# A change to a kernel

A Trainium2 kernel in Tile for eight cores. Each change is traced through the code before it is run; then its result is given, and at the end why.

## The inputs

From the reference program:

~~~python
kernel_name = 'mk_seq_preln_d1_jaxref_r8_dd3721'
_drawn_inputs = setup_float32
def setup_float32(seed: int=0):
    np.random.seed(seed)
    _w = jnp.asarray
    def _L0_attn_setup():
        import jax, jax.numpy as jnp
        import numpy as np
        B, L, D_IN, D_OUT, H, WIN = (1, 256, 128, 128, 16, 64)
        D_H = D_OUT // H
        key = jax.random.key(0)
        ks = jax.random.split(key, 5)
        s = 0.02
        return {'x': jax.random.normal(ks[0], (B, L, D_IN), dtype=jnp.float32), 'Wq': jax.random.normal(ks[1], (D_IN, D_OUT), dtype=jnp.float32) * s, 'Wk': jax.random.normal(ks[2], (D_IN, D_OUT), dtype=jnp.float32) * s, 'Wv': jax.random.normal(ks[3], (D_IN, D_OUT), dtype=jnp.float32) * s, 'Wo': jax.random.normal(ks[4], (D_OUT, D_IN), dtype=jnp.float32) * s}
    _L0_attn_in = _L0_attn_setup()
    def _L0_ffn_setup():
        import jax, jax.numpy as jnp
        import numpy as np
        TOP_K = 2
        CAPACITY_FACTOR = 1.0
        key = jax.random.key(0)
        ks = jax.random.split(key, 4)
        sl, bs, hs, ffn, E = (256, 8, 128, 512, 8)
        x = jax.random.normal(ks[0], (sl, bs, hs), dtype=jnp.float32)
        w_router = jax.random.normal(ks[1], (hs, E), dtype=jnp.float32) * 0.02
        w1 = jax.random.normal(ks[2], (E, hs, ffn), dtype=jnp.float32) * 0.02
        w2 = jax.random.normal(ks[3], (E, ffn, hs), dtype=jnp.float32) * 0.02
        bias = jnp.zeros((1, 1, hs), dtype=jnp.float32)
        return {'x': x, 'w_router': w_router, 'w1': w1, 'w2': w2, 'bias': bias}
    _L0_ffn_in = _L0_ffn_setup()
    _d = {'L0_attn_x': _L0_attn_in['x'], 'L0_attn_Wq': _L0_attn_in['Wq'], 'L0_attn_Wk': _L0_attn_in['Wk'], 'L0_attn_Wv': _L0_attn_in['Wv'], 'L0_attn_Wo': _L0_attn_in['Wo'], 'L0_ffn_w_router': _L0_ffn_in['w_router'], 'L0_ffn_w1': _L0_ffn_in['w1'], 'L0_ffn_w2': _L0_ffn_in['w2'], 'L0_ffn_bias': _L0_ffn_in['bias']}
    _x0 = _d['L0_attn_x']
    _d['L0_attn_x'] = jax.random.normal(jax.random.fold_in(jax.random.key(0), 1), (8, 1024, 128), dtype=_x0.dtype)
    del _x0
    return _d
def setup_float32(seed=0):
    import zlib
    import numpy as np
    out = dict(_drawn_inputs(seed))
    spreads = {'L0_ffn_bias': (0.0, 0.1)}
    factors = {'L0_attn_Wq': 8.0,
     'L0_attn_Wk': 8.0,
     'L0_attn_Wv': 8.0,
     'L0_attn_Wo': 7.971,
     'L0_ffn_w_router': 5.303,
     'L0_ffn_w1': 4.756,
     'L0_ffn_w2': 4.689}
    for name, (base, spread) in spreads.items():
        noise = np.random.default_rng([zlib.crc32(name.encode()), seed]).standard_normal(out[name].shape)
        drawn = base * np.exp(spread * noise) if base else spread * noise
        out[name] = jnp.asarray(drawn.astype(out[name].dtype))
    for name, factor in factors.items():
        out[name] = (out[name] * factor).astype(out[name].dtype)
    return out
def setup_inputs():
    return {k: jnp.asarray(v).astype(jnp.bfloat16) for k, v in setup_float32(0).items()}
~~~

## The kernel

This version passes the check below. Lines that stand in the diff are not repeated here, as marked.

~~~python
import ml_dtypes
import numpy as np
import concourse.bass as bass
from concourse import mybir
F32 = mybir.dt.float32
BF16 = mybir.dt.bfloat16
F16 = mybir.dt.float16
ALU = mybir.AluOpType
AF = mybir.ActivationFunctionType
AX = mybir.AxisListType
CORES = ("core_a", "core_b", "hbm")
SSCALE = 2.0**-16
def input_shard_spec():
    return {"L0_attn_x": (CORES, None, None)}
def _consts():
    p = np.arange(128)
    s = p // 32
    i = p % 32
    ident = np.eye(128)
    selT = (i[:, None] == i[None, :]).astype(np.float32)
    c = np.arange(96)
    age = c[None, :] - i[:, None]
    tri = np.where((age >= 0) & (age < 64), 0.0, -30000.0)
    tri4 = np.tile(tri, (1, 4))
    hm = np.repeat(((p // 8) % 4)[:, None] == np.arange(4)[None, :], 32, axis=1)
    vm = np.repeat(s[:, None] == np.arange(4)[None, :], 8, axis=1)
    ca = np.concatenate([ident, selT, tri4, hm, vm], 1).astype(np.float16)
    iota = np.tile((1000 + np.tile(np.arange(64), 8))[None, :], (128, 1))
    lstrict = (p[:, None] < p[None, :]).astype(np.float32)
    cb = np.concatenate([lstrict, iota], 1).astype(np.float16)
    tb = np.tile(-1e-6 * np.arange(8), (128, 2))
    cf = tb.astype(np.float32)
    sones = (((np.arange(32) // 8)[None, :] == s[:, None]) * SSCALE).astype(ml_dtypes.bfloat16)
    lt = np.repeat((np.arange(8)[None, :] < np.arange(8)[:, None]), 8, axis=1)
    return ca, cb, cf, sones, lt.astype(np.float32)
def kernel(tc, ins, outs):
    nc = tc.nc
    x, out = ins["L0_attn_x"], outs[0]
    pid = nc.sync.partition_id()
    ca_d, cb_d, cf_d, so_d, lt_d = [nc.inline_tensor(a, name=f"cst{k}") for k, a in enumerate(_consts())]
    Q = range(4)
    with (
        tc.tile_pool(name="w", bufs=1) as wp,
        tc.tile_pool(name="act", bufs=1) as ap,
        tc.tile_pool(name="tmp", bufs=2) as tp,
        tc.tile_pool(name="psb", bufs=2, space=bass.MemoryType.PSUM) as pb,
        tc.tile_pool(name="psa", bufs=2, space=bass.MemoryType.PSUM) as pa,
        tc.tile_pool(name="pss", bufs=2, space=bass.MemoryType.PSUM) as pss,
    ):
        big = lambda: pb.tile([128, 2, 512], F32, name="big")
        accb = lambda: pa.tile([128, 512], F32, name="accb")
        sm = lambda: pss.tile([128, 512], F32, name="sm")
        sm16 = lambda: pss.tile([128, 1024], F16, name="sm16", tag="sm")
        xv = x[0].rearrange("(q p c) d -> p q c d", q=4, c=2)
        xs = [ap.tile([128, 2, 128], BF16, name=f"xs{q}") for q in Q]
        ca = wp.tile([128, 800], F16, name="ca")
        cf = wp.tile([128, 16], F32, name="cf")
        cb = wp.tile([128, 640], F16, name="cb")
        sones = wp.tile([128, 32], BF16, name="sones")
        wqkv = [wp.tile([128, 128], BF16, name=f"wqkv{k}") for k in range(4)]
        wr = wp.tile([128, 8], BF16, name="wr")
        bias = wp.tile([128, 128], BF16, name="bias")
        lt = wp.tile([128, 64], F32, name="lt")
        w1 = wp.tile([128, 8, 512], BF16, name="w1")
        w2 = wp.tile([128, 8, 4, 128], BF16, name="w2")
        nc.sync.dma_start(out=xs[0][:], in_=xv[:, 0])
        nc.scalar.dma_start(out=ca[:, 0:128], in_=ca_d[:, 0:128])
        nc.sync.dma_start(out=xs[1][:], in_=xv[:, 1])
        nc.scalar.dma_start(out=wqkv[0][:], in_=ins["L0_attn_Wq"][:, :])
        nc.sync.dma_start(out=wqkv[1][:], in_=ins["L0_attn_Wk"][:, :])
        nc.scalar.preload_act_table_set("natural_log_exp_and_others")
        nc.sync.dma_start(out=wqkv[2][:], in_=ins["L0_attn_Wv"][:, :])
        nc.sync.dma_start(out=ca[:, 128:800], in_=ca_d[:, 128:800])
        nc.sync.dma_start(out=xs[2][:], in_=xv[:, 2])
        nc.sync.dma_start(out=xs[3][:], in_=xv[:, 3])
        nc.sync.dma_start(out=sones[:], in_=so_d[:, :])
        nc.sync.dma_start(out=wqkv[3][:], in_=ins["L0_attn_Wo"][:, :])
        nc.sync.dma_start(out=wr[:], in_=ins["L0_ffn_w_router"][:, :])
        nc.sync.dma_start(out=cf[:], in_=cf_d[:, :])
        nc.sync.dma_start(out=cb[:], in_=cb_d[:, :])
        nc.sync.dma_start(out=bias[:], in_=ins["L0_ffn_bias"][0].broadcast_to([128, 128]))
        nc.sync.dma_start(out=lt[:], in_=lt_d[bass.ds(pid, 1), :].broadcast_to([128, 64]))
        for e2 in range(2):
            es = slice(4 * e2, 4 * e2 + 4)
            nc.sync.dma_start(out=w1[:, es], in_=ins["L0_ffn_w1"][es].rearrange("e h f -> h e f"))
        for e2 in range(2):
            es = slice(4 * e2, 4 * e2 + 4)
            nc.sync.dma_start(out=w2[:, es], in_=ins["L0_ffn_w2"][es].rearrange("e (f c) h -> f e c h", c=4))
        ident, selT, tri4 = ca[:, 0:128], ca[:, 128:256], ca[:, 256:640]
        hm = ca[:, 640:768].rearrange("p (s i) -> p s i", s=4)
        vm = ca[:, 768:800].rearrange("p (s d) -> p s d", s=4)
        lstrict, iota = cb[:, 0:128], cb[:, 128:640]
        ones = wp.tile([128, 128], F16, name="ones")
        mhalf = wp.tile([128, 2], F32, name="mhalf")
        nc.gpsimd.memset(mhalf[:], -0.5)
# ... lines 96 to 251 stand in the diff
                nc.vector.max(out=m8[:, q, c], in_=lg[:, q, c])
# ... lines 253 to 265 stand in the diff
            )
# ... lines 267 to 281 stand in the diff
                    rv, lstrict, sel[:, :, c : c + 1].broadcast_to(sh), start=(c == 0), stop=False, skip_group_check=True
                )
            nc.tensor.matmul(rv[:, :, 1], ident, sel[:, :, 0], start=False, stop=False, skip_group_check=True)
            for q in range(3):
                for c in range(2):
                    nc.tensor.matmul(
                        rps[:, 16 * (q + 1) : 64], ones[:],
# ... lines 289 to 305 stand in the diff
            nc.vector.reciprocal(out=se[:], in_=se[:])
# ... lines 307 to 313 stand in the diff
            nc.vector.tensor_reduce(out=base[:], in_=cm[:].rearrange("p r e -> p e r"), axis=AX.X, op=ALU.add)
            rk = tp.tile([128, 8, 8], F32, name="rk")
            nc.vector.tensor_tensor(
                out=rk[:], in0=rks[:].rearrange("p (a e) -> p a e", e=8),
                in1=base[:].unsqueeze(1).broadcast_to([128, 8, 8]), op=ALU.add,
            )
            nc.vector.scalar_tensor_tensor(
                out=W16[:].rearrange("p q c e -> p (q c) e"), in0=rk[:], scalar=2047.5, in1=ex[:],
                op0=ALU.is_lt, op1=ALU.mult,
# ... lines 323 to 361 stand in the diff
                    nc.tensor.matmul(
                        ps[64 * c : 64 * c + 64, e : e + 1], OH[q][:, c, e], W16[:, q, c, e : e + 1],
                        start=True, stop=True,
# ... lines 365 to 387 stand in the diff
                out=mine[q][:].rearrange("p (c d) -> p c d", c=2), in0=ops[:, :, 0:128], in1=x2[q][:], op=ALU.add
            )
        def ship(q, cc, sem):
            inc = cc.remote_dma_broadcast_einops(every[q][:], mine[q][:], remote_sem=sem, repeat="R p f -> S p R f")
            cc.wait_inc(sem, inc, acquire=[every[q][:]])
# ... lines 393 to 418 stand in the diff
~~~

## The check

Each version is built for the chip and then run in the instruction-level simulator with its race detector on. The run must end, and the outputs must be finite and agree with the reference within bounds. A version can fail by a data race, a semaphore race, a deadlock, NaN or inf, wrong values, a read of memory that it has not written, or a refusal by the build. The simulator fills memory that was never written with NaN and refuses most reads of bytes that still belong to an earlier tile. Tile gives a tile its slot at its first write; tiles of one tag take their slots in the order in which the code first writes them, while other ready work may be reordered; a deadlock over slots is found when the kernel is built. The race detector takes semaphore waits and drains, with what follows from them, as order. Queue order serves between TensorE's matmuls and transposes, except in the row-tile case below; on another engine it does not order a compute instruction's write after an earlier compute instruction's read, whatever the distance. It also counts as data races, when nothing orders them, two engines on one PSUM bank and 32-partition quadrant, reads included; two matmuls from different row tiles of one tiling mode into one bank and quadrant; and two Pool instructions in which different Q7 cores both read or both write the same 16 partitions, the cores being counted from each operand's start partition. A wait on an engine's compute instruction covers its earlier compute instructions. Most reads of SBUF or PSUM bytes last written under another tensor's name are refused, padding included.

## Change 1, to the kernel above

~~~diff
--- before.py
+++ after.py
@@ -96,156 +96,177 @@
         eps = wp.tile([128, 1], F32, name="eps")
         nc.vector.memset(eps[:], 1e-5)
         nc.vector.memset(ones[:], 1.0)
-        def layernorm(src, dst, on_act):
-            st = tp.tile([128, 2, 6], F32, name="st")
-            mv = tp.tile([128, 2, 2], F32, name="mv")
+        def bn(src):
+            st = tp.tile([128, 2, 6], F32, name="st", bufs=4)
+            mv = tp.tile([128, 2, 2], F32, name="mv", bufs=8)
             for c in range(2):
                 nc.vector.bn_stats(out=st[:, c], in_=src[:, c])
+            for c in range(2):
                 nc.vector.bn_aggr(out=mv[:, c], in_=st[:, c])
-            rstd = tp.tile([128, 2], F32, name="rstd")
-            if on_act:
-                nc.scalar.activation(rstd[:], mv[:, :, 1], AF.Ln, bias=eps[:])
-                nc.scalar.activation(rstd[:], rstd[:], AF.Exp, scale=-0.5)
-            else:
-                nc.gpsimd.tensor_scalar(out=rstd[:], in0=mv[:, :, 1], scalar1=1e-5, scalar2=None, op0=ALU.add)
-                nc.gpsimd.tensor_tensor(out=rstd[:], in0=rstd[:], in1=mhalf[:], op=ALU.pow)
+            return mv
+        def rstd_act(mv):
+            r = tp.tile([128, 2], F32, name="rstd", bufs=8)
+            nc.scalar.activation(r[:], mv[:, :, 1], AF.Ln, bias=eps[:])
+            nc.scalar.activation(r[:], r[:], AF.Exp, scale=-0.5)
+            return r
+        def rstd_pool(mv):
+            r = tp.tile([128, 2], F32, name="rstd", bufs=8)
+            nc.gpsimd.tensor_scalar(out=r[:], in0=mv[:, :, 1], scalar1=1e-5, scalar2=None, op0=ALU.add)
+            nc.gpsimd.tensor_tensor(out=r[:], in0=r[:], in1=mhalf[:], op=ALU.pow)
+            return r
+        def normalize(src, dst, mv, r):
             for c in range(2):
                 nc.vector.tensor_scalar(
-                    out=dst[:, c], in0=src[:, c], scalar1=mv[:, c, 0:1], scalar2=rstd[:, c : c + 1],
+                    out=dst[:, c], in0=src[:, c], scalar1=mv[:, c, 0:1], scalar2=r[:, c : c + 1],
                     op0=ALU.subtract, op1=ALU.mult,
                 )
         qT = [ap.tile([128, 320], F16, name=f"qT{q}") for q in Q]
         kx = [ap.tile([128, 8, 4, 32], F16, name=f"kx{q}") for q in Q]
         vx = [ap.tile([128, 8, 4, 4, 8], F16, name=f"vx{q}") for q in Q]
+        kT = [ap.tile([128, 256], F16, name=f"kT{q}") for q in Q]
+        vc = [ap.tile([128, 8, 4, 8], F16, name=f"vc{q}") for q in Q]
+        xnT = [ap.tile([128, 256], F16, name=f"xnT{q}") for q in Q]
         nc.gpsimd.memset(qT[3][:, 256:320], 0.0)
-        def head(q):
-            xn = tp.tile([128, 2, 128], F16, name="xn")
-            layernorm(xs[q], xn, True)
-            xt_ps = sm16()
-            for c in range(2):
-                nc.tensor.transpose(xt_ps[:, c * 128 : (c + 1) * 128], xn[:, c], ident)
-            xnT = tp.tile([128, 256], F16, name="xnT")
+        S = {}
+        def h_bn(q):
+            S["mv", q] = bn(xs[q])
+            S["r", q] = rstd_act(S["mv", q])
+        def h_norm(q):
+            xn = tp.tile([128, 2, 128], F16, name="xn", bufs=3)
+            normalize(xs[q], xn, S["mv", q], S["r", q])
+            ps = sm16()
+            for c in range(2):
+                nc.tensor.transpose(ps[:, c * 128 : (c + 1) * 128], xn[:, c], ident)
+            S["hps", q] = ps
+        def h_qk(q):
             nc.vector.tensor_copy(
-                out=xnT[:].rearrange("p (t c) -> p c t", c=2),
-                in_=xt_ps[:, 0:256].rearrange("p (c t) -> p c t", c=2),
+                out=xnT[q][:].rearrange("p (t c) -> p c t", c=2),
+                in_=S["hps", q][:, 0:256].rearrange("p (c t) -> p c t", c=2),
             )
             ps = sm()
-            nc.tensor.matmul(ps[:, 0:256], wqkv[0][:], xnT[:], start=True, stop=True)
-            nc.tensor.matmul(ps[:, 256:512], wqkv[1][:], xnT[:], start=True, stop=True)
-            kT = tp.tile([128, 256], F16, name="kT")
+            nc.tensor.matmul(ps[:, 0:256], wqkv[0][:], xnT[q][:], start=True, stop=True)
+            nc.tensor.matmul(ps[:, 256:512], wqkv[1][:], xnT[q][:], start=True, stop=True)
+            nc.scalar.copy(kT[q][:], ps[:, 256:512])
             nc.scalar.copy(qT[q][:, 0:256], ps[:, 0:256])
-            nc.scalar.copy(kT[:], ps[:, 256:512])
             if q:
                 nc.gpsimd.tensor_copy(out=qT[q - 1][:, 256:320], in_=qT[q][:, 0:64])
-            nc.vector.tensor_tensor(
-                out=kx[q][:], in0=kT[:].rearrange("p (b i) -> p b i", i=32).unsqueeze(2).broadcast_to([128, 8, 4, 32]),
+        def h_kx(q):
+            nc.vector.tensor_tensor(
+                out=kx[q][:],
+                in0=kT[q][:].rearrange("p (b i) -> p b i", i=32).unsqueeze(2).broadcast_to([128, 8, 4, 32]),
                 in1=hm.unsqueeze(1).broadcast_to([128, 8, 4, 32]), op=ALU.mult,
             )
+        def h_v(q):
             ps = sm()
             for b in range(8):
                 for s in range(4):
                     nc.tensor.matmul(
-                        ps[32 * s : 32 * s + 32, 32 * b : 32 * b + 32], xnT[:, 32 * b : 32 * b + 32],
+                        ps[32 * s : 32 * s + 32, 32 * b : 32 * b + 32], xnT[q][:, 32 * b : 32 * b + 32],
                         wqkv[2][:].rearrange("p (g s d) -> p g s d", g=4, s=4)[:, :, s], start=True, stop=True,
                     )
-            vc = tp.tile([128, 8, 4, 8], F16, name="vc")
-            nc.scalar.copy(vc[:].rearrange("p b g d -> p (b g d)"), ps[:, 0:256])
+            nc.scalar.copy(vc[q][:].rearrange("p b g d -> p (b g d)"), ps[:, 0:256])
+        def h_vx(q):
             sh = [128, 32, 4, 8]
             nc.vector.tensor_tensor(
                 out=vx[q][:].rearrange("p b g s d -> p (b g) s d"),
-                in0=vc[:].rearrange("p b g d -> p (b g) d").unsqueeze(2).broadcast_to(sh),
+                in0=vc[q][:].rearrange("p b g d -> p (b g) d").unsqueeze(2).broadcast_to(sh),
                 in1=vm.unsqueeze(1).broadcast_to(sh), op=ALU.mult,
             )
         acc = [None] * 4
         first = [0] * 4
         tri2 = tri4.rearrange("p (j k c) -> p j k c", j=4, k=3)[:, :, 0:3:2]
-        def attn(q):
-            for u in range(2):
-                if q + u == 0:
-                    acc[0] = accb()
-                if u == 1 and q < 3:
-                    acc[q + 1] = accb()
-                ps = [big(), big()]
+        quads = [slice(32 * g, 32 * g + 32) for g in range(4)]
+        def sc(G):
+            q, u = divmod(G, 2)
+            ps = [big(), big()]
+            for g in range(4):
+                nc.tensor.matmul(
+                    ps[g // 2][:, g % 2, 0:384].rearrange("p (j k c) -> p j k c", j=4, k=3)[:, :, 0:3:2],
+                    selT[quads[g]], tri2[quads[g]], start=True, stop=False, skip_group_check=True,
+                )
+            for j in range(4):
+                b = 4 * u + j
                 for g in range(4):
-                    r = slice(32 * g, 32 * g + 32)
-                    nc.tensor.matmul(
-                        ps[g // 2][:, g % 2, 0:384].rearrange("p (j k c) -> p j k c", j=4, k=3)[:, :, 0:3:2],
-                        selT[r], tri2[r], start=True, stop=False, skip_group_check=True,
-                    )
-                for j in range(4):
-                    b = 4 * u + j
-                    for g in range(4):
-                        r = slice(32 * g, 32 * g + 32)
-                        nc.tensor.matmul(
-                            ps[g // 2][:, g % 2, j * 96 : (j + 1) * 96], kx[q][r, b].rearrange("p s i -> p (s i)"),
-                            qT[q][r, b * 32 : b * 32 + 96], start=False, stop=True, skip_group_check=True,
-                        )
-                Ps = []
-                for gp in range(2):
-                    P = tp.tile([128, 2, 384], BF16, name="P", bufs=6)
-                    nc.scalar.activation(P[:], ps[gp][:, :, 0:384], AF.Exp, scale=8.0**-0.5)
-                    Ps.append(P)
-                for j in range(4):
-                    b = 4 * u + j
-                    gb = 8 * q + b
-                    for qq in (q, q + 1):
-                        lo, hi = max(32 * gb, 256 * qq), min(32 * gb + 96, 256 * qq + 256)
-                        if lo >= hi or qq > 3:
-                            continue
-                        for k in range(2):
-                            for g in range(4):
-                                r = slice(32 * g, 32 * g + 32)
-                                lhsT = vx[q][:, b, g].rearrange("p s d -> p (s d)") if k == 0 else sones[:]
-                                oo = k * 256 - 256 * qq
-                                nc.tensor.matmul(
-                                    acc[qq][r, lo + oo : hi + oo], lhsT,
-                                    Ps[g // 2][:, g % 2, j * 96 + lo - 32 * gb : j * 96 + hi - 32 * gb],
-                                    start=(first[qq] < 4), stop=False, skip_group_check=True,
-                                )
-                                first[qq] += 1
-        order = mybir.DependencyInfo(mybir.DependencyClass.NoSync, mybir.DependencyReason.DATA)
-        pre_gelu = []
+                    nc.tensor.matmul(
+                        ps[g // 2][:, g % 2, j * 96 : (j + 1) * 96], kx[q][quads[g], b].rearrange("p s i -> p (s i)"),
+                        qT[q][quads[g], b * 32 : b * 32 + 96], start=False, stop=True, skip_group_check=True,
+                    )
+            Ps = []
+            for gp in range(2):
+                P = tp.tile([128, 2, 384], BF16, name="P", bufs=6)
+                nc.scalar.activation(P[:], ps[gp][:, :, 0:384], AF.Exp, scale=8.0**-0.5)
+                Ps.append(P)
+            S["P", G] = Ps
+        def pv(G):
+            q, u = divmod(G, 2)
+            Ps = S["P", G]
+            if G == 0:
+                acc[0] = accb()
+            if u == 1 and q < 3:
+                acc[q + 1] = accb()
+            for j in range(4):
+                b = 4 * u + j
+                gb = 8 * q + b
+                for qq in (q, q + 1):
+                    lo, hi = max(32 * gb, 256 * qq), min(32 * gb + 96, 256 * qq + 256)
+                    if lo >= hi or qq > 3:
+                        continue
+                    for k in range(2):
+                        for g in range(4):
+                            lhsT = vx[q][:, b, g].rearrange("p s d -> p (s d)") if k == 0 else sones[:]
+                            oo = k * 256 - 256 * qq
+                            nc.tensor.matmul(
+                                acc[qq][quads[g], lo + oo : hi + oo], lhsT,
+                                Ps[g // 2][:, g % 2, j * 96 + lo - 32 * gb : j * 96 + hi - 32 * gb],
+                                start=(first[qq] < 4), stop=False, skip_group_check=True,
+                            )
+                            first[qq] += 1
         x2 = [ap.tile([128, 2, 128], F32, name=f"x2{q}") for q in Q]
         xf = [ap.tile([128, 2, 128], F16, name=f"xf{q}") for q in Q]
         sel = ap.tile([128, 4, 2, 8], F16, name="sel")
         lg = ap.tile([128, 4, 2, 8], F32, name="lg")
         m8 = ap.tile([128, 4, 2, 8], F32, name="m8")
         OH = [ap.tile([128, 2, 8, 64], F16, name=f"OH{q}") for q in Q]
-        def post(q):
+        def p_ctx(q):
             ls = tp.tile([128, 256], F32, name="ls")
             nc.scalar.activation(ls[:], acc[q][:, 256:512], AF.Ln)
-            last_exp = nc.scalar.activation(ls[:], ls[:], AF.Exp, scale=-1.0)
-            if q == 3:
-                pre = nc.scalar.preload_act_table_set("gelu_apprx_tanh_and_others")
-                tc.add_manual_dep(pre.ins, last_exp.ins.name, order, reason="table order")
-                pre_gelu.append(pre.ins.name)
-            ctx = tp.tile([128, 256], F16, name="ctx")
+            nc.scalar.activation(ls[:], ls[:], AF.Exp, scale=-1.0)
+            ctx = ap.tile([128, 256], F16, name=f"ctx{q}")
             nc.vector.scalar_tensor_tensor(
                 out=ctx[:], in0=acc[q][:, 0:256], scalar=SSCALE, in1=ls[:], op0=ALU.mult, op1=ALU.mult
             )
+            S["ctx", q] = ctx
+        def p_res(q):
             ps = sm()
+            S["pps", q] = ps
             for c in range(2):
                 nc.tensor.matmul(
-                    ps[:, c * 128 : c * 128 + 128], ctx[:].rearrange("p (t c) -> p c t", c=2)[:, c], wqkv[3][:],
+                    ps[:, c * 128 : c * 128 + 128], S["ctx", q][:].rearrange("p (t c) -> p c t", c=2)[:, c], wqkv[3][:],
                     start=True, stop=True,
                 )
             nc.vector.tensor_tensor(
                 out=x2[q][:], in0=ps[:, 0:256].rearrange("p (c d) -> p c d", c=2), in1=xs[q][:], op=ALU.add
             )
-            layernorm(x2[q], xf[q], False)
+            S["mv2", q] = bn(x2[q])
+            S["r2", q] = rstd_pool(S["mv2", q])
+        def p_norm(q):
+            normalize(x2[q], xf[q], S["mv2", q], S["r2", q])
             nc.gpsimd.tensor_tensor(
                 out=x2[q][:], in0=x2[q][:], in1=bias[:].unsqueeze(1).broadcast_to([128, 2, 128]), op=ALU.add
             )
-            xt_ps = ps[:, 256:384].bitcast(F16)
+            xt_ps = S["pps", q][:, 256:384].bitcast(F16)
             for c in range(2):
                 nc.tensor.transpose(xt_ps[:, c * 128 : (c + 1) * 128], xf[q][:, c], ident)
+        def p_rt(q):
+            ps = S["pps", q]
             xfT = tp.tile([128, 256], F16, name="xfT")
-            nc.vector.tensor_copy(out=xfT[:], in_=xt_ps[:, 0:256])
-            ps = ps[:, 384:512]
-            for c in range(2):
-                nc.tensor.matmul(ps[:, c * 8 : c * 8 + 8], xfT[:, c * 128 : (c + 1) * 128], wr[:], start=True, stop=True)
-            nc.vector.tensor_tensor(
-                out=lg[:, q], in0=ps[:, 0:16].rearrange("p (c e) -> p c e", c=2),
+            nc.vector.tensor_copy(out=xfT[:], in_=ps[:, 256:384].bitcast(F16))
+            for c in range(2):
+                nc.tensor.matmul(
+                    ps[:, 384 + c * 8 : 392 + c * 8], xfT[:, c * 128 : (c + 1) * 128], wr[:], start=True, stop=True
+                )
+            nc.vector.tensor_tensor(
+                out=lg[:, q], in0=ps[:, 384:400].rearrange("p (c e) -> p c e", c=2),
                 in1=cf[:].rearrange("p (c e) -> p c e", c=2), op=ALU.add,
             )
             for c in range(2):
@@ -253,13 +274,19 @@
             nc.vector.tensor_tensor(
                 out=sel[:, q], in0=lg[:, q], in1=m8[:, q, :, 1:2].broadcast_to([128, 2, 8]), op=ALU.is_ge
             )
-            ps = ps[:, 64:128]
-            nc.tensor.matmul(ps[:, 0:16], lstrict, sel[:, q].rearrange("p c e -> p (c e)"), start=True, stop=True)
-            qv = tp.tile([128, 2, 8], F16, name="qv")
+            nc.tensor.matmul(
+                ps[:, 448:464], lstrict, sel[:, q].rearrange("p c e -> p (c e)"), start=True, stop=True
+            )
+        def p_qv(q):
+            ps = S["pps", q]
+            qv = tp.tile([128, 2, 8], F16, name="qv", bufs=4)
+            S["qv", q] = qv
             nc.vector.scalar_tensor_tensor(
-                out=qv[:], in0=sel[:, q], scalar=1000.0, in1=ps[:, 0:16].rearrange("p (c e) -> p c e", c=2),
+                out=qv[:], in0=sel[:, q], scalar=1000.0, in1=ps[:, 448:464].rearrange("p (c e) -> p c e", c=2),
                 op0=ALU.mult, op1=ALU.add,
             )
+        def p_oh(q):
+            qv = S["qv", q]
             nc.vector.tensor_tensor(
                 out=OH[q][:], in0=qv[:].unsqueeze(3).broadcast_to([128, 2, 8, 64]),
                 in1=iota.rearrange("p (e j) -> p e j", e=8).unsqueeze(1).broadcast_to([128, 2, 8, 64]), op=ALU.is_equal,
@@ -267,15 +294,17 @@
         W16 = ap.tile([128, 4, 2, 8], F16, name="W16")
         ct = ap.tile([128, 8], F32, name="ct")
         cts = ap.tile([128, 8, 8], F32, name="cts")
-        def ranks(cc, recv):
+        rks = ap.tile([128, 64], F32, name="rks")
+        ex = ap.tile([128, 8, 8], F32, name="rex")
+        def r_send(cc, recv):
             sh = [128, 4, 2, 8]
             cps = sm()
             nc.tensor.matmul(cps[:, 0:64], ones[:], sel[:].rearrange("p q c e -> p (q c e)"), start=True, stop=True)
             nc.vector.tensor_reduce(
                 out=ct[:], in_=cps[:, 0:64].rearrange("p (a e) -> p e a", e=8), axis=AX.X, op=ALU.add
             )
-            inc = cc.remote_dma_broadcast_einops(cts[:], ct[:], remote_sem=recv, repeat="R p f -> S p R f")
-            rps = cps[:, 128:192]
+            S["inc"] = cc.remote_dma_broadcast_einops(cts[:], ct[:], remote_sem=recv, repeat="R p f -> S p R f")
+            rps = sm()
             rv = rps[:, 0:64].rearrange("p (q c e) -> p q c e", q=4, c=2)
             for c in range(2):
                 nc.tensor.matmul(
@@ -289,17 +318,16 @@
                         sel[:, q, c : c + 1].broadcast_to([128, 2 * (3 - q), 8]),
                         start=False, stop=False, skip_group_check=True,
                     )
-            rks = ap.tile([128, 64], F32, name="rks")
             nc.vector.tensor_copy(out=rks[:], in_=rps[:, 0:64])
+        def r_soft():
             l3 = lg[:].rearrange("p q c e -> p (q c) e")
             m3 = m8[:].rearrange("p q c e -> p (q c) e")
             d = tp.tile([128, 8, 8], F32, name="rd")
             nc.vector.tensor_tensor(out=d[:], in0=l3, in1=m3[:, :, 0:1].broadcast_to([128, 8, 8]), op=ALU.subtract)
             t = tp.tile([128, 8, 8], F32, name="rt")
-            nc.scalar.activation(t[:], d[:], AF.Tanh, scale=0.5)
+            tanh = nc.scalar.activation(t[:], d[:], AF.Tanh, scale=0.5)
             nc.vector.tensor_scalar(out=d[:], in0=t[:], scalar1=-1.0, scalar2=1.0, op0=ALU.mult, op1=ALU.add)
             nc.vector.reciprocal(out=d[:], in_=d[:])
-            ex = tp.tile([128, 8, 8], F32, name="rex")
             nc.vector.scalar_tensor_tensor(out=ex[:], in0=t[:], scalar=1.0, in1=d[:], op0=ALU.add, op1=ALU.mult)
             se = tp.tile([128, 8], F32, name="se")
             nc.vector.tensor_reduce(out=se[:], in_=ex[:], axis=AX.X, op=ALU.add)
@@ -307,7 +335,8 @@
             s3 = sel[:].rearrange("p q c e -> p (q c) e")
             nc.vector.tensor_tensor(out=ex[:], in0=ex[:], in1=se[:].unsqueeze(2).broadcast_to([128, 8, 8]), op=ALU.mult)
             nc.vector.tensor_tensor(out=ex[:], in0=ex[:], in1=s3, op=ALU.mult)
-            cc.wait_inc(recv, inc, acquire=[cts[:]])
+        def r_valid(cc, recv):
+            cc.wait_inc(recv, S["inc"], acquire=[cts[:]])
             cm = tp.tile([128, 8, 8], F32, name="cm")
             nc.vector.tensor_tensor(out=cm[:], in0=cts[:], in1=lt[:].rearrange("p (a b) -> p a b", a=8), op=ALU.mult)
             base = tp.tile([128, 8], F32, name="base")
@@ -323,39 +352,37 @@
             )
         mine = [ap.tile([128, 256], BF16, name=f"mine{q}") for q in Q]
         every = [ap.tile([128, 8, 256], BF16, name=f"every{q}") for q in Q]
-        hTs, OHTs = {}, {}
-        def front(q):
+        def f_gather(q):
             xg = tp.tile([128, 8, 2, 64], F16, name="xg")
-            for c in range(2):
-                ps = sm()
+            S["xg", q] = xg
+            ps = big()
+            for c in range(2):
                 nc.tensor.matmul(
-                    ps[:], xf[q][:, c], OH[q][:, c].rearrange("p e j -> p (e j)"), start=True, stop=True
+                    ps[:, c], xf[q][:, c], OH[q][:, c].rearrange("p e j -> p (e j)"), start=True, stop=True
                 )
-                nc.scalar.copy(xg[:, :, c], ps[:].rearrange("p (e j) -> p e j", e=8))
-            hT = []
-            for e2 in range(4):
-                ps = big()
-                for ee in range(2):
-                    e = 2 * e2 + ee
-                    for f in range(4):
-                        nc.tensor.matmul(
-                            ps[:, ee, f * 128 : f * 128 + 128], w1[:, e].rearrange("p (f c) -> p c f", c=4)[:, f],
-                            xg[:, e].rearrange("p c j -> p (c j)"), start=True, stop=True,
-                        )
-                h = tp.tile([128, 2, 4, 128], BF16, name="hT", bufs=12)
-                gelu = nc.scalar.activation(h[:].rearrange("p a f s -> p a (f s)"), ps[:], AF.Gelu_apprx_tanh)
-                tc.add_manual_dep(gelu.ins, pre_gelu[0], order, reason="table order")
-                hT.append(h)
-            hTs[q] = hT
+            nc.scalar.copy(xg[:].rearrange("p e c j -> p c e j"), ps[:].rearrange("p c (e j) -> p c e j", e=8))
+        def f_up(q, e2):
+            ps = big()
+            for ee in range(2):
+                e = 2 * e2 + ee
+                for f in range(4):
+                    nc.tensor.matmul(
+                        ps[:, ee, f * 128 : f * 128 + 128], w1[:, e].rearrange("p (f c) -> p c f", c=4)[:, f],
+                        S["xg", q][:, e].rearrange("p c j -> p (c j)"), start=True, stop=True,
+                    )
+            h = tp.tile([128, 2, 4, 128], BF16, name="hT", bufs=10)
+            nc.scalar.activation(h[:].rearrange("p a f s -> p a (f s)"), ps[:], AF.Gelu_apprx_tanh)
+            S["h", q, e2] = h
+        def f_oht(q):
             tps = sm16()
             for e in range(8):
                 for c in range(2):
                     nc.tensor.transpose(tps[64 * c : 64 * c + 64, 128 * e : 128 * e + 128], OH[q][:, c, e], ident)
-            OHT = tp.tile([128, 8, 128], F16, name="OHT", bufs=4)
-            nc.scalar.copy(OHT[:].rearrange("p e t -> p (e t)"), tps[:])
-            OHTs[q] = OHT
-        def back(q):
-            hT, OHT = hTs[q], OHTs[q]
+            OHT = tp.tile([128, 8, 128], F16, name="OHT")
+            nc.vector.tensor_copy(out=OHT[:].rearrange("p e t -> p (e t)"), in_=tps[:])
+            S["OHT", q] = OHT
+            S["ys", q] = tp.tile([128, 8, 128], F16, name="ys")
+        def f_ws(q):
             ps = sm()
             for e in range(8):
                 for c in range(2):
@@ -365,23 +392,29 @@
                     )
             ws = tp.tile([128, 8], F32, name="ws")
             nc.vector.tensor_copy(out=ws[:], in_=ps[:, 0:8])
-            ys = tp.tile([128, 8, 128], F16, name="ys")
-            for e4 in range(2):
-                yps = accb()
-                yv = yps[:].rearrange("p (e d) -> p e d", e=4)
-                for ee in range(4):
-                    e = 4 * e4 + ee
-                    for f in range(4):
-                        nc.tensor.matmul(yv[:, ee], hT[e // 2][:, e % 2, f], w2[:, e, f], start=(f == 0), stop=(f == 3))
-                nc.vector.tensor_tensor(
-                    out=ys[:, 4 * e4 : 4 * e4 + 4], in0=yv,
-                    in1=ws[:, 4 * e4 : 4 * e4 + 4].unsqueeze(2).broadcast_to([128, 4, 128]), op=ALU.mult,
-                )
+            S["ws", q] = ws
+        def f_down(q, e2):
+            if e2 % 2 == 0:
+                S["y", q] = accb()
+            yv = S["y", q][:].rearrange("p (e d) -> p e d", e=4)
+            for ee in range(2):
+                e = 2 * e2 + ee
+                for f in range(4):
+                    nc.tensor.matmul(
+                        yv[:, e % 4], S["h", q, e2][:, ee, f], w2[:, e, f], start=(f == 0), stop=(f == 3)
+                    )
+        def f_ys(q, e4):
+            yv = S["y", q][:].rearrange("p (e d) -> p e d", e=4)
+            nc.vector.tensor_tensor(
+                out=S["ys", q][:, 4 * e4 : 4 * e4 + 4], in0=yv,
+                in1=S["ws", q][:, 4 * e4 : 4 * e4 + 4].unsqueeze(2).broadcast_to([128, 4, 128]), op=ALU.mult,
+            )
+        def f_comb(q):
             ops = big()
             for e in range(8):
                 for c in range(2):
                     nc.tensor.matmul(
-                        ops[:, c, 0:128], OHT[64 * c : 64 * c + 64, e], ys[64 * c : 64 * c + 64, e],
+                        ops[:, c, 0:128], S["OHT", q][64 * c : 64 * c + 64, e], S["ys", q][64 * c : 64 * c + 64, e],
                         start=(e == 0), stop=(e == 7),
                     )
             nc.vector.tensor_tensor(
@@ -393,26 +426,112 @@
             nc.sync.dma_start(
                 out=out[:, 256 * q : 256 * q + 256, :].rearrange("r (p c) d -> p r (c d)", c=2), in_=every[q][:]
             )
+        ET = mybir.EngineType
         with tc.collective(
             replica_groups=[list(range(8))], shared_outs=[cts[:]] + [e[:] for e in every], sems=5
-        ) as cc:
-            head(0)
-            head(1)
-            attn(0)
-            head(2)
-            attn(1)
-            head(3)
-            post(0)
-            attn(2)
-            post(1)
-            attn(3)
-            post(2)
-            post(3)
-            front(0)
-            front(1)
-            ranks(cc, cc.sems[0])
+        ) as cc, tc.manual_schedule(engines={ET.PE, ET.Activation, ET.DVE}):
+            h_bn(0)
+            h_bn(1)
+            h_norm(0)
+            h_qk(0)
+            h_norm(1)
+            h_kx(0)
+            h_v(0)
+            h_qk(1)
+            sc(0)
+            h_vx(0)
+            h_kx(1)
+            h_v(1)
+            h_bn(2)
+            h_bn(3)
+            h_norm(2)
+            sc(1)
+            pv(0)
+            h_vx(1)
+            h_qk(2)
+            sc(2)
+            pv(1)
+            h_kx(2)
+            h_v(2)
+            h_norm(3)
+            p_ctx(0)
+            sc(3)
+            pv(2)
+            h_vx(2)
+            h_qk(3)
+            p_res(0)
+            sc(4)
+            pv(3)
+            h_kx(3)
+            h_v(3)
+            p_ctx(1)
+            p_norm(0)
+            sc(5)
+            pv(4)
+            h_vx(3)
+            p_rt(0)
+            p_res(1)
+            sc(6)
+            pv(5)
+            p_ctx(2)
+            p_qv(0)
+            p_oh(0)
+            p_norm(1)
+            sc(7)
+            pv(6)
+            p_res(2)
+            p_rt(1)
+            f_gather(0)
+            pv(7)
+            p_ctx(3)
+            nc.scalar.preload_act_table_set("gelu_apprx_tanh_and_others")
+            p_qv(1)
+            p_oh(1)
+            p_norm(2)
+            p_res(3)
+            f_up(0, 0)
+            p_rt(2)
+            f_up(0, 1)
+            p_norm(3)
+            p_qv(2)
+            f_up(0, 2)
+            p_rt(3)
+            p_qv(3)
+            r_send(cc, cc.sems[0])
+            f_up(0, 3)
+            f_gather(1)
+            r_soft()
+            f_oht(0)
+            p_oh(2)
+            p_oh(3)
+            for e2 in range(4):
+                f_up(1, e2)
+                if e2 == 1:
+                    f_down(0, 0)
+                    f_down(0, 1)
+            f_gather(2)
+            r_valid(cc, cc.sems[0])
             for q in Q:
-                back(q)
+                f_ws(q)
+                f_ys(q, 0)
+                if q < 2:
+                    f_up(q + 2, 0)
+                f_down(q, 2)
+                if q < 2:
+                    f_up(q + 2, 1)
+                f_down(q, 3)
+                f_ys(q, 1)
+                if q < 3:
+                    f_oht(q + 1)
+                if q < 2:
+                    f_up(q + 2, 2)
+                if q < 3:
+                    f_down(q + 1, 0)
+                if q < 2:
+                    f_up(q + 2, 3)
+                f_comb(q)
+                if q < 3:
+                    f_down(q + 1, 1)
+                if q == 0:
+                    f_gather(3)
                 ship(q, cc, cc.sems[1 + q])
-                if q < 2:
-                    front(q + 2)
~~~

### Trace

1. Hunks in order.
- `layernorm` splits into `bn`, `rstd_act`, `rstd_pool`, `normalize`; tags `st` (4), `mv` and `rstd` (8).
- `kT`, `vc`, `xnT` become per-q tiles in `ap`; `head` splits into `h_bn` to `h_vx`; `xn` gets 3 bufs.
- `attn` splits into `sc(G)` (both `big` slots, two `P`) and `pv(G)` (`acc`).
- `post` splits into `p_ctx` to `p_oh`; one `sm` tile lives in `S["pps", q]` from `p_res` to `p_qv`.
- `ranks` becomes `r_send`, `r_soft`, `r_valid`; `rps` gets its own `sm` bank; `rks` and `ex` sit in `ap`.
- `front`/`back` become `f_*`; the gather uses one `big` for both c; `hT` 12 to 10, `OHT` 4 to 2 and copied on DVE.
- The call list is hand-ordered under `tc.manual_schedule` for PE, Activation, DVE; the gelu preload loses its manual deps.

2. Does every read follow its write in the code? `sc(1)` has b=7 reading `qT[0]` columns 224:320; 256:320 come from the Pool copy in `h_qk(1)`, called before `sc(0)`. `sc(0)` ends at column 192. `sc(3)` needs `h_qk(2)`, called before `sc(2)`; `sc(5)` needs `h_qk(3)`, before `sc(4)`; `sc(7)` uses the memset of `qT[3]`. `kx[1]` is made before `sc(2)`, `kx[2]` before `sc(4)`, `kx[3]` before `sc(6)`. `vx[0]` precedes `pv(0)`, `vx[1]` precedes `pv(2)`, `vx[2]` precedes `pv(4)`, `vx[3]` precedes `pv(6)`. Each is in place.

3. Is an accumulator read before its last matmul? For `pv(0)`, gb=3 ends at 192, so `acc[1]` is untouched and unneeded. In `pv(1)`, gb=6 and 7 spill past 256 into `acc[1]`, created there by `if u == 1`. `acc[0]` is finished after `pv(1)`, and `p_ctx(0)` comes later. `acc[1]` finishes at `pv(3)`, with `p_ctx(1)` after; `acc[2]` at `pv(5)`; `acc[3]` at `pv(7)`. The four starting matmuls (`first[qq] < 4`) hit one quadrant each, so bits are cleared once per quadrant, as the Trainium skill's PSUM page demands for groups sharing a bank.

4. Two `accb` slots: `acc[2]` is first written in `pv(3)` and needs `acc[0]` released by `p_ctx(0)`, earlier in all three orders. `acc[3]` in `pv(5)` needs `p_ctx(1)`, called before `sc(5)`. `f_down(0, 0)` needs `acc[2]`, released by `p_ctx(2)`; `f_down(0, 2)` takes the other after `p_ctx(3)`, or the first one after `f_ys(0, 0)`. `f_down(1, 0)` needs a release by `f_ys(0, 0)`, called earlier. `S["y", q]` is replaced at e2=2, after `f_ys(q, 0)` has been traced. No cycle appears.

5. Two `sm` slots are the tightest place. `h_norm(1)` holds one until `h_qk(1)`; `h_v(0)` uses the other, freed by ACT copies of `h_qk(0)`. The same shape holds for q=2 and 3. `p_res(0)` takes pps0, `h_v(3)` takes the other slot and its `nc.scalar.copy(vc[q]...)` frees it, then `p_res(1)` takes that while pps0 is still held. Would strict rotation lock here? It would: `p_res(1)` would wait for `p_qv(0)`, which is later on DVE. But a slot comes from the free pool at first write, so pps1 gets the slot of `h_v(3)`.

6. Onwards: `p_qv(0)` frees pps0 before `p_res(2)`; `p_qv(1)` frees pps1 before `p_res(3)`; `p_qv(2)` and `p_qv(3)` free both before `cps` and `rps` in `r_send`. At no call are three alive. `f_oht(0)` needs one freed by the DVE reduce or `rks` copy, both earlier. `f_ws` and `f_oht` each copy out at once on DVE. The gather was moved to `big`, so it does not enter this count.

7. `big`: `sc(G)` needs both slots; the exps of `sc(G-1)` release them and stand earlier on ACT, needing two `P` of six. `sc(3)` needs `P` of G=0, read by `pv(0)`, which is before `sc(2)`. After `sc(7)` each `f_gather` and `f_up` is released by one ACT instruction. `f_comb` is released by the DVE add directly after its matmuls. Clear.

8. `hT` with ten slots: `f_up(2, 1)` is the tenth tile; `f_up(2, 2)`, the eleventh, needs `h(0,0)`, read by `f_down(0, 0)` during the q=1 up loop. `f_up(3, 3)`, the sixteenth, needs six released: `h(0,*)`, `h(1,0)`, `h(1,1)`; `f_down(1, 1)` is in iteration 0 and `f_up(3, 3)` is in iteration 1. `OHT` with two: `f_oht(2)` in iteration 1 needs `f_comb(0)`, already called; `f_oht(3)` needs `f_comb(1)`. `xg`: `f_gather(2)` follows all `f_up(0, *)`, and `f_gather(3)` follows `f_up(1, 3)`. `ys(2)` is first written after `f_comb(0)`. All release in time.

9. Can the activation table be wrong? The preload follows `p_ctx(3)`, the last Ln/Exp: the second norm uses Pool `pow`. After it come copies, Gelu and Tanh. The passing kernel ran Tanh beside Gelu with only ordering hints, and the skill's ScalarE page says the compiler places a load where a set is missing. With ACT in written order nothing slips past the preload.

10. PSUM conflicts. The pps bank is touched by PE, then DVE, at columns 0:256, 256:384, 384:400, 448:464; each producer-consumer pair depends on the previous, and Tile tracks a bank across engines. Row tiles: `sc` gives each g its own bank (`ps[g // 2][:, g % 2]`); `f_comb` gives each c its own bank. Reuse of those banks passes through an ACT or DVE release, so different row tiles are never unordered in one bank. `rps` in its own bank still starts with c=0 over all 64 columns, then adds.

11. Operands. The gather copy reads `[128, 2, 8, 64]` from two banks into a permuted `xg`, three free dims, SBUF fp16 output; each matmul writes 512 columns of one bank. `OHT` on DVE reads fp16 PSUM, legal at element alignment. Pool touches only SBUF. Space: `ap` gains about 8 KiB, `hT` and `OHT` lose 8 KiB; small.

12. Router values: `ex` and `rks` are written once by `r_soft` and `r_send` and read by `r_valid`; `S["inc"]` is set before the wait. `x2` gets its bias on Pool after both normalizes read it, a tracked write after read. `cts` is read only after `cc.wait_inc(recv, S["inc"], acquire=[cts[:]])`; `ship` keeps sems 1 to 4. How `manual_schedule` treats the wait itself is not shown.

13. Weighing: no read before its write, no over-full tag, no shared bank without order. The riskiest access is `p_res(1)` writing a new `sm` tile while pps0 lives; the `vc[q]` copy of `h_v(3)` closes it. The remaining doubt is a build deadlock if slots behaved otherwise. The forecast is that the version passes.

Verdict before the run: it passes the check (chance of passing: 84 in 100).

### Result

The version passed the check.

## Why change 1 passed

A near version deadlocked:

~~~text
concourse.bass_interp.DeadlockException: Deadlock detected!
Tile sm_1136 (needed by I-1137, InstMatmult from kernel.py::299) is waiting for a slot of tag 'sm' (without tag= or offset=, a tile's tag is its name) of pool 'pss' (bufs=2); all of that tag's slots are held by sm_1067, sm_994.
If the tiles on a line above must be live at the same time, raise bufs= for their tag or give some of them another tag.
Core 0, ins I-1138, InstTensorReduce from kernel.py::300 deadlocked waiting for instruction I-1137, InstMatmult from kernel.py::299 to complete in instruction I-1138
[cut]
~~~

From that version to this one:

~~~diff
--- before.py
+++ after.py
@@ -278,11 +278,14 @@
                 ps[:, 448:464], lstrict, sel[:, q].rearrange("p c e -> p (c e)"), start=True, stop=True
             )
-        def p_oh(q):
+        def p_qv(q):
             ps = S["pps", q]
-            qv = tp.tile([128, 2, 8], F16, name="qv")
+            qv = tp.tile([128, 2, 8], F16, name="qv", bufs=4)
+            S["qv", q] = qv
             nc.vector.scalar_tensor_tensor(
                 out=qv[:], in0=sel[:, q], scalar=1000.0, in1=ps[:, 448:464].rearrange("p (c e) -> p c e", c=2),
                 op0=ALU.mult, op1=ALU.add,
             )
+        def p_oh(q):
+            qv = S["qv", q]
             nc.vector.tensor_tensor(
                 out=OH[q][:], in0=qv[:].unsqueeze(3).broadcast_to([128, 2, 8, 64]),
@@ -472,4 +475,5 @@
             pv(5)
             p_ctx(2)
+            p_qv(0)
             p_oh(0)
             p_norm(1)
@@ -482,4 +486,5 @@
             p_ctx(3)
             nc.scalar.preload_act_table_set("gelu_apprx_tanh_and_others")
+            p_qv(1)
             p_oh(1)
             p_norm(2)
@@ -489,6 +494,8 @@
             f_up(0, 1)
             p_norm(3)
+            p_qv(2)
             f_up(0, 2)
             p_rt(3)
+            p_qv(3)
             r_send(cc, cc.sems[0])
             f_up(0, 3)
~~~

The tightest place is tag `sm`, which has two slots, at `r_send`. `p_res(2)` and `p_res(3)` each take a slot and keep it in `S["pps", q]` until the last read of columns `448:464`. That read is now in `p_qv`, and `p_qv(2)` and `p_qv(3)` stand before `r_send(cc, cc.sems[0])`. Both slots can therefore be released before `cps = sm()` gets its first write, and `rps = sm()` then takes the other.

In the near version that read was inside `p_oh`, and `p_oh(2)` and `p_oh(3)` are called after `r_send`. The message says sm_1136, needed by matmul I-1137, waits while sm_1067 and sm_994 hold both slots, and that I-1138, an InstTensorReduce, waits for I-1137. The names fit `cps` and the `tensor_reduce` into `ct`; by the call list the only `sm` tiles then alive are those of `p_res(2)` and `p_res(3)`, so these are the holders. On DVE, in written order, the reduce stood ahead of the reads that would free a slot, so the wait closed on itself.

Splitting off `p_qv` lets the large `is_equal` work of `p_oh` stay late while only the small PSUM read moves early. The deciding rule is that slots are taken at first write and held until the tile's accessors finish: the first half comes from the check's statement of Tile, the second from the Tile page, whose release of a tile depends on all accessors, and the message shows two tiles that still hold their slots. The run shows only the simulator's pass.

On a chip. No chip run of this version is shown, and a pass in the simulator leaves that open.

The trace in hindsight. Step 6 decided it: "`p_qv(2)` and `p_qv(3)` free both before `cps` and `rps` in `r_send`" is exactly the line the near version lacked. Step 13 instead named `p_res(1)` as the riskiest access; its closing by the `vc[q]` copy holds.

Step 5 is false in "The same shape holds for q=2 and 3": no `h_v` stands between `h_norm(2)` and `h_qk(2)`, or between `h_norm(3)` and `h_qk(3)`. The slot count is unharmed.

Step 12 is false in "`ex` and `rks` are written once": `r_soft` writes `ex` three times, once by `scalar_tensor_tensor` and twice by in-place multiplies. All three precede `r_valid`.

The result settles step 13's doubt about a build deadlock. Step 12's open point has an answer: by default `cc.wait_inc` executes nothing and holds no engine, and this core's later accesses of `cts` wait for the count.

To carry over. When a hand-ordered schedule keeps a PSUM tile alive across stages, count the live tiles of its tag at each new first write, and check that the last reader of an old tile stands before, in its engine's order, any instruction that needs the new one.
